# Tail of the first attention layer: order of the last PSUM turns, and split of the final LayerNorm scale into two chunk pairs

A Trainium2 kernel in raw Bass, reviewed for correctness before it was run.

## The reference

~~~python
import numpy as np
import jax
import jax.numpy as jnp
def _softmax(x, axis=-1):
    return jax.nn.softmax(x, axis=axis)
def _gelu(x):
    return jax.nn.gelu(x, approximate=True)
def _silu(x):
    return jax.nn.silu(x)
def _sigmoid(x):
    return jax.nn.sigmoid(x)
def _layernorm(x, axis=-1, eps=1e-05):
    m = jnp.mean(x, axis=axis, keepdims=True)
    v = jnp.var(x, axis=axis, keepdims=True)
    return (x - m) / jnp.sqrt(v + eps)
def _scatter_add(tgt, idx, src, axis=0):
    return tgt.at[idx].add(src)
def _segment_sum(src, seg, n):
    return jax.ops.segment_sum(src, seg, n)
kernel_name = 'mk_seq_preln_d2_jaxref_r8_d79041'
def setup_inputs(seed: int=0):
    np.random.seed(seed)
    _w = jnp.asarray
    def _L0_attn_setup():
        import jax, jax.numpy as jnp
        import numpy as np
        N_HEADS = 16
        WINDOW = 128
        EPS = 1e-06
        NEG_INF = -1e+30
        def _l2norm(t):
            n = jnp.sqrt(jnp.sum(t * t, axis=-1, keepdims=True))
            return t / jnp.maximum(n, EPS)
        key = jax.random.key(seed)
        ks = jax.random.split(key, 5)
        B, T, D = (2, 256, 128)
        scale = 1.0 / np.sqrt(D)
        return {'x': jax.random.normal(ks[0], (B, T, D), dtype=jnp.float32), 'Wq': jax.random.normal(ks[1], (D, D), dtype=jnp.float32) * scale, 'Wk': jax.random.normal(ks[2], (D, D), dtype=jnp.float32) * scale, 'Wv': jax.random.normal(ks[3], (D, D), dtype=jnp.float32) * scale, 'Wo': jax.random.normal(ks[4], (D, D), dtype=jnp.float32) * scale}
    _L0_attn_in = _L0_attn_setup()
    def _L0_ffn_setup():
        import jax, jax.numpy as jnp
        import numpy as np
        S, B, H, I, E = (64, 2, 128, 352, 8)
        key = jax.random.key(seed)
        ks = jax.random.split(key, 5)
        return {'hidden_states': jax.random.normal(ks[0], (S, B, H), dtype=jnp.float32), 'router_w': jax.random.normal(ks[1], (E, H), dtype=jnp.float32) * 0.02, 'gate_w': jax.random.normal(ks[2], (E, I, H), dtype=jnp.float32) * 0.02, 'up_w': jax.random.normal(ks[3], (E, I, H), dtype=jnp.float32) * 0.02, 'down_w': jax.random.normal(ks[4], (E, H, I), dtype=jnp.float32) * 0.02}
    _L0_ffn_in = _L0_ffn_setup()
    def _L1_attn_setup():
        import jax, jax.numpy as jnp
        import numpy as np
        H = 16
        DH = 64
        M = 32
        ITERS = 6
        K = 13
        def moore_penrose_inverse(a, iters=ITERS):
            a_abs = jnp.abs(a)
            col = a_abs.sum(axis=-1)
            row = a_abs.sum(axis=-2)
            z = jnp.swapaxes(a, -1, -2) / (jnp.max(col) * jnp.max(row))
            I = jnp.eye(a.shape[-1], dtype=a.dtype)
            for _ in range(iters):
                az = a @ z
                z = 0.25 * z @ (13 * I - az @ (15 * I - az @ (7 * I - az)))
            return z
        key = jax.random.key(seed)
        k1, k2, k3, k4 = jax.random.split(key, 4)
        b, n, dim = (4, 512, 128)
        inner = H * DH
        x = jax.random.normal(k1, (b, n, dim), dtype=jnp.float32)
        w_qkv = jax.random.normal(k2, (dim, 3 * inner), dtype=jnp.float32) * 0.02
        w_conv = jax.random.normal(k3, (H, 1, K, 1), dtype=jnp.float32) * 0.1
        w_fc = jax.random.normal(k4, (inner, dim), dtype=jnp.float32) * 0.02
        b_fc = jnp.zeros((dim,), dtype=jnp.float32)
        return {'x': x, 'w_qkv': w_qkv, 'w_conv': w_conv, 'w_fc': w_fc, 'b_fc': b_fc}
    _L1_attn_in = _L1_attn_setup()
    def _L1_ffn_setup():
        import jax, jax.numpy as jnp
        import numpy as np
        DIM = 128
        INTER = 64
        E = 8
        TOP_K = 2
        ROUTE_SCALE = 1.0
        key = jax.random.key(seed)
        ks = jax.random.split(key, 8)
        s_d = 1.0 / np.sqrt(DIM)
        s_f = 1.0 / np.sqrt(INTER)
        x = jax.random.normal(ks[0], (2, 256, DIM), dtype=jnp.float32)
        gate_w = jax.random.uniform(ks[1], (E, DIM), jnp.float32, -s_d, s_d)
        wg = jax.random.uniform(ks[2], (E, INTER, DIM), jnp.float32, -s_d, s_d)
        wu = jax.random.uniform(ks[3], (E, INTER, DIM), jnp.float32, -s_d, s_d)
        wd = jax.random.uniform(ks[4], (E, DIM, INTER), jnp.float32, -s_f, s_f)
        sg = jax.random.uniform(ks[5], (INTER, DIM), jnp.float32, -s_d, s_d)
        su = jax.random.uniform(ks[6], (INTER, DIM), jnp.float32, -s_d, s_d)
        sd = jax.random.uniform(ks[7], (DIM, INTER), jnp.float32, -s_f, s_f)
        return {'x': x, 'gate_w': gate_w, 'wg': wg, 'wu': wu, 'wd': wd, 'sg': sg, 'su': su, 'sd': sd}
    _L1_ffn_in = _L1_ffn_setup()
    _d = {'L0_attn_x': _L0_attn_in['x'], 'L0_attn_Wq': _L0_attn_in['Wq'], 'L0_attn_Wk': _L0_attn_in['Wk'], 'L0_attn_Wv': _L0_attn_in['Wv'], 'L0_attn_Wo': _L0_attn_in['Wo'], 'L0_ffn_router_w': _L0_ffn_in['router_w'], 'L0_ffn_gate_w': _L0_ffn_in['gate_w'], 'L0_ffn_up_w': _L0_ffn_in['up_w'], 'L0_ffn_down_w': _L0_ffn_in['down_w'], 'L1_attn_w_qkv': _L1_attn_in['w_qkv'], 'L1_attn_w_conv': _L1_attn_in['w_conv'], 'L1_attn_w_fc': _L1_attn_in['w_fc'], 'L1_attn_b_fc': _L1_attn_in['b_fc'], 'L1_ffn_gate_w': _L1_ffn_in['gate_w'], 'L1_ffn_wg': _L1_ffn_in['wg'], 'L1_ffn_wu': _L1_ffn_in['wu'], 'L1_ffn_wd': _L1_ffn_in['wd'], 'L1_ffn_sg': _L1_ffn_in['sg'], 'L1_ffn_su': _L1_ffn_in['su'], 'L1_ffn_sd': _L1_ffn_in['sd']}
    _x0 = _d['L0_attn_x']
    _d['L0_attn_x'] = jax.random.normal(jax.random.fold_in(jax.random.key(seed), 1), (1, 2048, 128), dtype=_x0.dtype)
    del _x0
    return _d
def reference(L0_attn_x, L0_attn_Wq, L0_attn_Wk, L0_attn_Wv, L0_attn_Wo, L0_ffn_router_w, L0_ffn_gate_w, L0_ffn_up_w, L0_ffn_down_w, L1_attn_w_qkv, L1_attn_w_conv, L1_attn_w_fc, L1_attn_b_fc, L1_ffn_gate_w, L1_ffn_wg, L1_ffn_wu, L1_ffn_wd, L1_ffn_sg, L1_ffn_su, L1_ffn_sd):
    def _L0_attn_ref(x, Wq, Wk, Wv, Wo):
        import jax, jax.numpy as jnp
        import numpy as np
        N_HEADS = 16
        WINDOW = 128
        EPS = 1e-06
        NEG_INF = -1e+30
        def _l2norm(t):
            n = jnp.sqrt(jnp.sum(t * t, axis=-1, keepdims=True))
            return t / jnp.maximum(n, EPS)
        B, T, D = x.shape
        H, hd = (N_HEADS, D // N_HEADS)
        def proj(W):
            return jnp.einsum('btd,ed->bte', x, W).reshape(B, T, H, hd).transpose(0, 2, 1, 3)
        q = _l2norm(proj(Wq))
        k = _l2norm(proj(Wk))
        v = proj(Wv)
        attn = jnp.einsum('bhqd,bhkd->bhqk', q, k)
        pos = jnp.arange(T)
        rel = pos[None, :] - pos[:, None]
        mask = (rel < 0) | (rel >= WINDOW)
        base = jnp.linspace(0.0, 1.0, H, dtype=x.dtype)
        slopes = jnp.power(jnp.asarray(2.0, x.dtype), -(8.0 * base))
        alibi = -jnp.abs(rel).astype(x.dtype)[None, :, :] * slopes[:, None, None]
        bias = jnp.where(mask[None, :, :], jnp.asarray(NEG_INF, x.dtype), alibi)
        attn = jax.nn.softmax(attn + bias[None], axis=-1)
        out = jnp.einsum('bhqk,bhkd->bhqd', attn, v)
        out = out.transpose(0, 2, 1, 3).reshape(B, T, D)
        return jnp.einsum('btd,ed->bte', out, Wo)
    def _L0_ffn_ref(hidden_states, router_w, gate_w, up_w, down_w):
        import jax, jax.numpy as jnp
        import numpy as np
        S, B, H, I, E = (64, 2, 128, 352, 8)
        router_logits = jnp.einsum('sbh,eh->sbe', hidden_states, router_w)
        routing_indices = jnp.argmax(router_logits, axis=-1)
        out = jnp.zeros_like(hidden_states)
        for e in range(E):
            mask = (routing_indices == e)[..., None]
            xe = jnp.where(mask, hidden_states, 0.0)
            g = jnp.einsum('sbh,ih->sbi', xe, gate_w[e])
            u = jnp.einsum('sbh,ih->sbi', xe, up_w[e])
            ye = jnp.einsum('sbi,hi->sbh', jax.nn.silu(g) * u, down_w[e])
            out = out + jnp.where(mask, ye, 0.0)
        return out
    def _L1_attn_ref(x, w_qkv, w_conv, w_fc, b_fc):
        import jax, jax.numpy as jnp
        import numpy as np
        H = 16
        DH = 64
        M = 32
        ITERS = 6
        K = 13
        def moore_penrose_inverse(a, iters=ITERS):
            a_abs = jnp.abs(a)
            col = a_abs.sum(axis=-1)
            row = a_abs.sum(axis=-2)
            z = jnp.swapaxes(a, -1, -2) / (jnp.max(col) * jnp.max(row))
            I = jnp.eye(a.shape[-1], dtype=a.dtype)
            for _ in range(iters):
                az = a @ z
                z = 0.25 * z @ (13 * I - az @ (15 * I - az @ (7 * I - az)))
            return z
        b, n, dim = x.shape
        scale = DH ** (-0.5)
        qkv = x @ w_qkv
        q, k, v = jnp.split(qkv, 3, axis=-1)
        split_heads = lambda t: t.reshape(b, n, H, DH).transpose(0, 2, 1, 3)
        q, k, v = (split_heads(q) * scale, split_heads(k), split_heads(v))
        l = n // M
        q_l = q.reshape(b, H, M, l, DH).sum(axis=3) / l
        k_l = k.reshape(b, H, M, l, DH).sum(axis=3) / l
        sim1 = jnp.einsum('bhid,bhjd->bhij', q, k_l)
        sim2 = jnp.einsum('bhid,bhjd->bhij', q_l, k_l)
        sim3 = jnp.einsum('bhid,bhjd->bhij', q_l, k)
        attn1 = jax.nn.softmax(sim1, axis=-1)
        attn2 = jax.nn.softmax(sim2, axis=-1)
        attn3 = jax.nn.softmax(sim3, axis=-1)
        attn2_inv = moore_penrose_inverse(attn2)
        out = attn1 @ attn2_inv @ (attn3 @ v)
        res = jax.lax.conv_general_dilated(out, w_conv, window_strides=(1, 1), padding=((K // 2, K // 2), (0, 0)), feature_group_count=H, dimension_numbers=('NCHW', 'OIHW', 'NCHW'))
        out = out + res
        out = out.transpose(0, 2, 1, 3).reshape(b, n, H * DH)
        out = out @ w_fc + b_fc
        return out
    def _L1_ffn_ref(x, gate_w, wg, wu, wd, sg, su, sd):
        import jax, jax.numpy as jnp
        import numpy as np
        DIM = 128
        INTER = 64
        E = 8
        TOP_K = 2
        ROUTE_SCALE = 1.0
        B, S, D = x.shape
        xf = x.reshape(-1, D)
        N = xf.shape[0]
        scores = jax.nn.softmax(xf @ gate_w.T, axis=-1)
        _, idx = jax.lax.top_k(scores, TOP_K)
        weights = jnp.take_along_axis(scores, idx, axis=-1) * ROUTE_SCALE
        cw = jnp.zeros((N, E), dtype=xf.dtype)
        cw = cw.at[jnp.arange(N)[:, None], idx].add(weights)
        g = jnp.einsum('nd,efd->nef', xf, wg)
        u = jnp.einsum('nd,efd->nef', xf, wu)
        h = jax.nn.silu(g) * u
        y = jnp.einsum('nef,edf->ned', h, wd)
        routed = jnp.einsum('ned,ne->nd', y, cw)
        shared = jax.nn.silu(xf @ sg.T) * (xf @ su.T) @ sd.T
        return (routed + shared).reshape(B, S, D)
    x = L0_attn_x
    x = x + _L0_attn_ref(_layernorm(x, axis=-1), L0_attn_Wq, L0_attn_Wk, L0_attn_Wv, L0_attn_Wo)
    x = x + _L0_ffn_ref(_layernorm(x, axis=-1), L0_ffn_router_w, L0_ffn_gate_w, L0_ffn_up_w, L0_ffn_down_w)
    x = x + _L1_attn_ref(_layernorm(x, axis=-1), L1_attn_w_qkv, L1_attn_w_conv, L1_attn_w_fc, L1_attn_b_fc)
    x = x + _L1_ffn_ref(_layernorm(x, axis=-1), L1_ffn_gate_w, L1_ffn_wg, L1_ffn_wu, L1_ffn_wd, L1_ffn_sg, L1_ffn_su, L1_ffn_sd)
    return x
_drawn_inputs = setup_inputs
def setup_inputs(seed=0):
    import zlib
    import numpy as np
    out = dict(_drawn_inputs(seed))
    spreads = {'L1_attn_b_fc': (0.0, 0.1)}
    factors = {'L0_ffn_router_w': 6.327,
     'L0_ffn_gate_w': 6.025,
     'L0_ffn_up_w': 5.964,
     'L0_ffn_down_w': 5.977,
     'L1_attn_w_qkv': 8.0,
     'L1_attn_w_conv': 8.0,
     'L1_attn_w_fc': 8.0,
     'L1_ffn_gate_w': 6.249,
     'L1_ffn_wg': 5.493,
     'L1_ffn_wu': 5.4,
     'L1_ffn_wd': 5.325,
     'L1_ffn_sg': 8.0,
     'L1_ffn_su': 8.0,
     'L1_ffn_sd': 8.0}
    for name, (base, spread) in spreads.items():
        noise = np.random.default_rng([zlib.crc32(name.encode()), seed]).standard_normal(out[name].shape)
        drawn = base * np.exp(spread * noise) if base else spread * noise
        out[name] = jnp.asarray(drawn.astype(out[name].dtype))
    for name, factor in factors.items():
        out[name] = (out[name] * factor).astype(out[name].dtype)
    return out
~~~

## The kernel before

This version passed the check below.

Parts that the change does not touch are left out, as marked.

~~~python
from contextlib import ExitStack
import concourse.bass as bass
from concourse import mybir
ALU = mybir.AluOpType
ACT = mybir.ActivationFunctionType
AX = mybir.AxisListType.X
F32 = mybir.dt.float32
BF16 = mybir.dt.bfloat16
I32 = mybir.dt.int32
NT = 16
NS = 32
NTS = 23
NSTRIP = 64
NW = 18
NFILL = 12
class Sems:
    def __init__(self, nc, ctx):
        self.nc, self.ctx, self.by_name = nc, ctx, {}
    def __getitem__(self, name):
        if name not in self.by_name:
            self.by_name[name] = self.ctx.enter_context(self.nc.semaphore("s_" + name))
        return self.by_name[name]
# ... lines 23 to 37 left out
class Memory:
    def __init__(self, nc, ctx):
        def sb(name, words, parts=128, dt=F32):
            return ctx.enter_context(nc.sbuf_tensor(name, [parts, words], dt))
        self.xs = nc.dram_tensor("xs", (9 * 2048, 131), F32, kind="Internal").ap()
        self.ys = nc.dram_tensor("ys", (2048 + NTS * 128, 130), F32, kind="Internal").ap()
        self.xs_fill = self.xs.rearrange("(p k) d -> p (k d)", p=128)
        self.ys_v = self.ys[0:2048, :].rearrange("(c p) d -> p c d", p=128)
        PSA = self.PSA = ctx.enter_context(nc.psum_tensor("ps", [128, 4096], F32))
        PS = self.PS = [PSA[:, 512 * i:512 * i + 512] for i in range(8)]
        X = self.X = sb("X", 16 * 139)
        XN = self.XN = sb("XN", 2048)
        XNT = self.XNT = sb("XNT", 2048)
        RA = self.RA = sb("RA", 16384)
        RB = self.RB = sb("RB", 8192)
        RC = self.RC = sb("RC", NS * 8 * 18 + 16)
        RD = self.RD = sb("RD", 4096)
        RE = self.RE = sb("RE", 4096)
        RP = self.RP = sb("RP", 6144)
# ... lines 57 to 65 left out
        self.mv = sb("mv", 32)
        self.sd = sb("sd", 16)
        self.sd0 = sb("sd0", 16)
        self.rs = sb("rs", 16)
        self.nt = sb("nt", 16)
        sm = self.sm = sb("sm", 1320)
        self.zero = sb("zero", 8)
        self.rt = sb("rt", 8)
        self.cst = sb("cst", 360)
# ... lines 75 to 81 left out
        self.mx, self.m2 = rou[:, 128:136], rou[:, 136:152]
        self.XL = X[:, :].rearrange("p (c d) -> p c d", d=139)
        self.Xv, self.LGS = self.XL[:, :, 3:131], self.XL[:, :, 131:139]
        self.XNv = XN[:, :].rearrange("p (c d) -> p c d", d=128)
        self.XNTv = XNT[:, :].rearrange("p (c d) -> p c d", d=128)
# ... lines 87 to 114 left out
        F = RP
# ... lines 116 to 136 left out
        F = RP[:, 4096:6144]
# ... lines 138 to 151 left out
        F = RP
# ... lines 153 to 155 left out
        self.pr, self.oh2, self.p2, self.cw = (F[:, 4096 + 128 * k:4224 + 128 * k] for k in range(4))
        self.rm1, self.rm2 = F[:, 4608:4624], F[:, 4624:4640]
    def cell(self, b, g, a, n):
        return self.P[b % 3][:, 480 * g + a:480 * g + a + n]
    def cells(self, b, h, n):
        return self.P[b % 3][:, 960 * h:960 * h + 960].rearrange("p (k z) -> p k z", k=2)[:, :, 0:n]
NB = 22
SERVED = {0: 1, 5: 2, 9: 3}
def strips_of(b):
    return range(3 * b, min(3 * b + 3, NSTRIP))
def last_strip(k):
    return min(8 * k + 11, NSTRIP - 1)
def ends_in(k):
    return last_strip(k) // 3
def outputs_after(b):
    return [k for k in range(8) if min(ends_in(k) + (2 if k < 5 else 1), NB - 1) == b]
ROUTED = [(0, 4), (4, 8), (8, 12), (12, 14), (14, 16)]
RANKED = {2: 0, 4: 1, 6: 2, 7: 3}
def order_of_turns():
    turns = []
    for b in range(NB + 2):
        if b < NB:
            turns.append(("scores", b))
        if b in SERVED:
            turns.append(("serve", SERVED[b]))
        if b >= 2:
            turns += [("output", k) for k in outputs_after(b - 2)]
    n = turns.index(("output", 7))
    return turns[0:n] + [("square", 0), ("output", 7), ("square", 1), ("table", 0), ("square", 2), ("square", 3)]
TURNS = order_of_turns()
PAIRS = [(kind, k, h) for kind, k in TURNS for h in range(2 if kind in ("scores", "serve") else 1)]
def pair_of(kind, k, h=0):
    return 2 * (PAIRS.index((kind, k, h)) % 3)
def wait_pair(w, kind, k, h=0):
    n = PAIRS.index((kind, k, h)) - 3
    if n >= 0:
        kind, k, h = PAIRS[n]
        if kind == "scores":
            w.wait_ge("ad", 2 * k + h + 1)
        elif kind == "output":
            w.wait_ge("x1", k + 1)
            if k in RANKED:
                w.wait_ge("ps", 3 * RANKED[k] + 1)
        elif kind == "square":
            w.wait_ge("me", 2 * k + 2)
        elif h == 0:
            w.wait_ge("qn", 2 * k + 2)
        else:
            values_made(w, k)
def finish_banks(m, b):
    if b == 0:
        return m.PS[5:8]
    k, v = pair_of("serve", b, 0), pair_of("serve", b, 1)
    return [m.PS[k], m.PS[k + 1], m.PS[v]]
def keys_made(w, b):
    if b == 0:
        w.wait_ge("kbv", 2)
# ... lines 213 to 219 left out
def out_bank(m, k):
    return m.PS[pair_of("output", k)]
def rank_bank(m, i):
    k = [k for k in RANKED if RANKED[k] == i]
    return m.PS[pair_of("output", k[0]) + 1] if k else m.PS[pair_of("table", 0)]
def count_bank(m):
    return m.PS[pair_of("table", 0) + 1]
def attention0_tensor(e, w, S, m):
    PS, ident, XNTv = m.PS, m.ident, m.XNTv
# ... lines 229 to 307 left out
    def scores(b):
# ... lines 309 to 314 left out
        for i in range(len(strips_of(b))):
# ... lines 316 to 319 left out
            for g in range(4):
                r = slice(32 * g, 32 * g + 32)
                t = e.matmul(PS[pair_of("scores", b, g // 2) + g % 2][:, 160 * i:160 * i + 160], m.KB[r, s, :, :],
                             m.QT[r, 32 * s:32 * s + 160], start=True, stop=True)
        t.then_inc(S["sc"], 1)
    def pv(s):
# ... lines 326 to 342 left out
        t.then_inc(S["pv"], 1)
    def output(k):
        wait_pair(w, "output", k)
        w.wait_ge("otn", k + 1)
        w.wait_ge("wre", 2)
# ... lines 348 to 351 left out
    def rank(i, bank):
# ... lines 353 to 358 left out
            t = e.matmul(bank[:, 8 * (d - a):8 * (b - a)].rearrange("p (c e) -> p c e", e=8), m.tri[:, 128:256],
                         m.OH[:, 8 * c:8 * c + 8].unsqueeze(1).to_broadcast([128, b - d, 8]), start=False, stop=True,
                         skip_group_check=True)
        t.then_inc(S["rk"], 1)
    def square(x):
        wait_pair(w, "square", x)
        w.wait_ge("ldw1", 48)
        lhs, rhs = (m.WqT, m.WkT) if x < 2 else (m.WkT, m.WqT)
        for i in range(2):
            for c in range(4):
                h = 4 * c + 2 * (x % 2) + i
                t = e.matmul(PS[pair_of("square", x) + i][:, 128 * c:128 * c + 128], lhs[:, h, :], rhs[:, h, :],
                             start=True, stop=True)
            t.then_inc(S["mp2"], 1)
    for b in range(NB + 2):
        if b < NB:
            scores(b)
        if b in SERVED:
            serve(SERVED[b])
        if b >= 2:
            for s in strips_of(b - 2):
                pv(s)
            for k in outputs_after(b - 2):
                if k == 7:
                    square(0)
                output(k)
                if k in RANKED:
                    rank(RANKED[k], rank_bank(m, RANKED[k]))
    square(1)
    wait_pair(w, "table", 0)
    rank(4, rank_bank(m, 4))
    for c in range(16):
        t = e.matmul(count_bank(m)[:, 0:8], m.tri[:, 128:256], m.OH[:, 8 * c:8 * c + 8], start=c == 0, stop=c == 15)
    t.then_inc(S["rk"], 1)
    square(2)
    square(3)
def attention0_vector(e, w, S, m):
    X, PS = m.Xv, m.PS
    def norm0(b):
        f = slice(4 * b, 4 * b + 4)
        w.wait_ge(f"ldx{b}", 16)
        for c in range(4 * b, 4 * b + 4):
            e.bn_stats(m.st[:, 6 * c:6 * c + 6], X[:, c, :]).then_inc(S["bn0"], 1)
        for c in range(4 * b, 4 * b + 4):
            w.wait_ge("bn0", 4 * b + c + 1)
            e.bn_aggr(m.mv[:, 2 * c:2 * c + 2], m.st[:, 6 * c:6 * c + 6]).then_inc(S["bn0"], 1)
        w.wait_ge("bn0", 8 * b + 8)
        e.tensor_scalar(m.sd0[:, f], m.var[:, f, 1], 1e-5, None, ALU.add).then_inc(S["va"], 1)
        w.wait_ge("sq", b + 1)
        e.reciprocal(m.rs[:, f], m.sd0[:, f]).then_inc(S["rs"], 1)
        w.wait_ge("rs", b + 1)
        for c in range(4 * b, 4 * b + 4):
            e.tensor_scalar(m.XNv[:, c, :], X[:, c, :], m.mv[:, 2 * c:2 * c + 1], m.rs[:, c:c + 1],
                            ALU.subtract, ALU.mult).then_inc(S["xn0"], 1)
    def roots(b):
        f = slice(128 * b, 128 * b + 128)
        w.wait_ge("nrm", b + 1)
        e.tensor_scalar(m.RN[:, f], m.RN[:, f], 1e-6, None, ALU.max).then_inc(S["rn"], 1)
        w.wait_ge("rn", 2 * b + 1)
        e.reciprocal(m.RN[:, f], m.RN[:, f]).then_inc(S["rn"], 1)
    def normal(b):
        q = slice(128 + 512 * b, 640 + 512 * b)
        bank = finish_banks(m, b)
        w.wait_ge("qkc", 4 * b + 4)
# ... lines 423 to 428 left out
    def values():
        w.wait_ge("mv", 1)
        w.wait_ge("zvb", 2)
        for h in range(2):
            r = slice(32 * h, 32 * h + 32)
            e.tensor_copy(m.VB[r, 0:16, :, 8 * h:8 * h + 8], finish_banks(m, 0)[2][r, :].rearrange(
                "p (t g d) -> p t g d", g=4, d=8)).then_inc(S["vbv"], 1)
    def logits_in(b):
        f = slice(4 * b, 4 * b + 4)
        w.wait_ge("lxm", b + 1)
        w.wait_ge("sq", b + 1)
        e.tensor_tensor(m.LGS[:, 4 * b:4 * b + 4, :], PS[b % 2][:, 0:32].rearrange("p (c x) -> p c x", x=8), over(m.sd0[:, f], 8),
                        ALU.mult).then_inc(S["lx"], 1)
# ... lines 442 to 453 left out
    for h in range(2):
        e.tensor_scalar(m.KB[:, 0:16, h, :], m.KN.rearrange("p (t k) -> p t k", k=32), m.hmask[:, h:h + 1], None,
                        ALU.mult).then_inc(S["kbv"], 1)
    values()
# ... lines 458 to 461 left out
    w.wait_ge("ldr", 16)
    e.tensor_copy(m.XL[:, :, 0], m.cst[:, 320:336]).then_inc(S["cps"], 1)
    w.wait_ge("ldt0", 16)
    e.tensor_copy(m.tri[:, :], m.trif).then_inc(S["cps"], 1)
# ... lines 466 to 475 left out
        e.tensor_tensor(out.rearrange("p k (i c) -> p k i c", i=n), bank.rearrange("p k (i c) -> p k i c", i=n),
                        bias.unsqueeze(2).to_broadcast([128, 2, n, 160]), ALU.add).then_inc(S["ad"], 1)
    def normed(k):
        ev = m.EV[k % 2]
        w.wait_ge("evo", k + 1)
        e.transpose(m.TS, ev[:, 256:512]).then_inc(S["dn"], 1)
        w.wait_ge("dn", 3 * k + 1)
        e.reciprocal(m.RS.rearrange("p (j h) -> p j h", h=4),
                     m.TS.rearrange("p (j h r) -> p j h r", h=4, r=8)[:, :, :, 0]).then_inc(S["dn"], 1)
        w.wait_ge("dn", 3 * k + 2)
        if k:
            w.wait_ge("otn", k)
        e.transpose(m.RT, m.RS.rearrange("p (j h) -> p j h", h=4).unsqueeze(3).to_broadcast([128, 8, 4, 8])
                    ).then_inc(S["dn"], 1)
        if k >= 5:
            divided(e, w, S, m, k)
    def finished(k):
        w.wait_ge("mwo", k + 1)
        w.wait_ge("lx", 4)
        e.tensor_tensor(m.XL[:, 2 * k:2 * k + 2, 3:139], out_bank(m, k)[:, 0:272].rearrange("p (z d) -> p z d", z=2),
                        m.XL[:, 2 * k:2 * k + 2, 3:139], ALU.add).then_inc(S["x1"], 1)
    def stats(k):
        w.wait_ge("x1", k + 1)
        for c in (2 * k, 2 * k + 1):
            e.bn_stats(m.st[:, 6 * c:6 * c + 6], X[:, c, :]).then_inc(S["bn1"], 1)
        for c in (2 * k, 2 * k + 1):
            w.wait_ge("bn1", 2 * k + c + 1)
            e.bn_aggr(m.XL[:, c, 1:3], m.st[:, 6 * c:6 * c + 6]).then_inc(S["bn1"], 1)
    w8 = m.cst[:, 0:8]
    def choose(i):
        a, b = ROUTED[i]
        n = b - a
        val = e3(m.val[:, 0:8 * n])
        w.wait_ge("x1", b // 2)
        w.wait_ge("ldr", 16)
        e.tensor_reduce(m.mx[:, 0:n], m.LGS[:, a:b, :], AX, ALU.max).then_inc(S["oh"], 1)
        w.wait_ge("oh", 5 * i + 1)
        e.tensor_tensor(val, m.LGS[:, a:b, :], over(m.mx[:, 0:n], 8), ALU.is_equal).then_inc(S["oh"], 1)
        w.wait_ge("oh", 5 * i + 2)
        e.tensor_tensor(val, val, w8.unsqueeze(1).to_broadcast([128, n, 8]), ALU.mult).then_inc(S["oh"], 1)
        w.wait_ge("oh", 5 * i + 3)
        e.tensor_reduce(m.m2[:, a:b], val, AX, ALU.max).then_inc(S["oh"], 1)
        w.wait_ge("oh", 5 * i + 4)
        e.tensor_tensor(e3(m.OH[:, 8 * a:8 * b]), w8.unsqueeze(1).to_broadcast([128, n, 8]), over(m.m2[:, a:b], 8),
                        ALU.is_equal).then_inc(S["oh"], 1)
    def place(i):
        a, b = ROUTED[i]
        n = b - a
        w.wait_ge("rk", i + 1)
        e.tensor_tensor(e3(m.pl[:, 0:8 * n]), e3(rank_bank(m, i)[:, 0:8 * n]), e3(m.OH[:, 8 * a:8 * b]),
                        ALU.mult).then_inc(S["ps"], 1)
        w.wait_ge("ps", 3 * i + 1)
        e.tensor_reduce(m.mx[:, 4:4 + n], e3(m.pl[:, 0:8 * n]), AX, ALU.add).then_inc(S["ps"], 1)
        w.wait_ge("ps", 3 * i + 2)
        e.scalar_tensor_tensor(m.POS[:, a:b], m.m2[:, a:b], 2048.0, m.mx[:, 4:4 + n], ALU.mult,
                               ALU.add).then_inc(S["ps"], 1)
    for kind, b in TURNS:
        if kind == "scores":
            biased(b, 0)
            biased(b, 1)
            if b in SERVED:
                normal(SERVED[b])
            for k in range(7):
                if ends_in(k) + 2 == b:
                    normed(k)
        elif kind == "output":
            if b == 7:
                normed(7)
            finished(b)
            if b < 7:
                stats(b)
            if b in RANKED:
                place(RANKED[b])
            for i in range(5):
                if ROUTED[i][1] == 2 * b + 2:
                    choose(i)
    stats(7)
    w.wait_ge("bn1", 32)
    e.tensor_scalar(m.sd[:, 12:16], m.XL[:, 12:16, 2], 1e-5, None, ALU.add).then_inc(S["va"], 1)
    place(4)
    w.wait_ge("sq", 5)
    e.reciprocal(m.XL[:, 12:16, 2], m.sd[:, 12:16]).then_inc(S["rs"], 1)
    w.wait_ge("rs", 5)
    e.scalar_tensor_tensor(m.XL[:, 12:16, 1], m.XL[:, 12:16, 1], -1.0, m.XL[:, 12:16, 2], ALU.mult,
                           ALU.mult).then_inc(S["nm1"], 1)
def divided(e, w, S, m, k):
    w.wait_ge("dn", 3 * k + 3)
    if k >= 2:
        w.wait_ge("mwo", k - 1)
    e.tensor_tensor(m.OTN[k % 2], m.EV[k % 2][:, 0:256], m.RT, ALU.mult).then_inc(S["otn"], 1)
def newton_step(e, w, S, m, a, b, k, name, base, after, value):
    x, y, u = m.sd[:, a:b], m.rs[:, a:b], m.nt[:, a:b]
    if k == 0:
        w.wait_ge(after, value)
        e.tensor_scalar(x, m.var[:, a:b, 1], 1e-5, None, ALU.add).then_inc(S[name], 1)
        return
    w.wait_ge(name, base + k)
    if k == 1:
        e.tensor_scalar(y.bitcast(I32), x.bitcast(I32), -0.5, float(0x5f3759df), ALU.mult, ALU.add).then_inc(S[name], 1)
    elif k % 3 == 2:
        e.scalar_tensor_tensor(u, y, -0.5, x, ALU.mult, ALU.mult).then_inc(S[name], 1)
    elif k % 3 == 0:
        e.tensor_tensor(u, u, y, ALU.mult).then_inc(S[name], 1)
    else:
        e.scalar_tensor_tensor(y, u, 1.5, y, ALU.add, ALU.mult).then_inc(S[name], 1)
def attention0_scalar(e, w, S, m):
    PS = m.PS
    def root(b):
        f = slice(4 * b, 4 * b + 4)
        w.wait_ge("va", b + 1)
        e.activation(m.sd0[:, f], m.sd0[:, f], ACT.Sqrt).then_inc(S["sq"], 1)
    def turned0(b):
        w.wait_ge("tp0", b + 1)
        e.activation(m.XNT[:, 512 * b:512 * b + 512], PS[b % 2], ACT.Copy).then_inc(S["ev0"], 1)
    def projected(b, z):
        f = slice(512 * z, 512 * z + 512)
        w.wait_ge("mqk", 2 * b + z + 1)
        e.activation(m.QK[b][:, f], PS[2 + z], ACT.Copy).then_inc(S["qkc"], 1)
# ... lines 594 to 596 left out
    def roots(b):
        w.wait_ge("ssq", 2 * b + 2)
        e.activation(m.RN[:, 128 * b:128 * b + 128], PS[4][:, 0:128], ACT.Sqrt).then_inc(S["nrm"], 1)
    def values(b, heads):
        bank = finish_banks(m, b)[2]
        w.wait_ge("mv", b + 1)
        w.wait_ge("zvb", 2)
        for h in heads:
            r = slice(32 * h, 32 * h + 32)
            e.activation(m.VB[r, 16 * b:16 * b + 16, :, 8 * h:8 * h + 8],
                         bank[r, :].rearrange("p (t g d) -> p t g d", g=4, d=8), ACT.Copy).then_inc(S["vba"], 1)
# ... lines 608 to 634 left out
    roots(3)
    w.wait_ge("zr", 1)
    e.activation(m.RC[:, 4544:4545], m.zero[:, 0:1], ACT.Exp).then_inc(S["wexp"], 1)
    def weights(b, h):
        v = m.cells(b, h, 160 * len(strips_of(b)))
        w.wait_ge("ad", 2 * b + h + 1)
        e.activation(v, v, ACT.Exp).then_inc(S["exp"], 1)
    def out(k):
        w.wait_ge("pv", last_strip(k) + 1)
        if k >= 2:
            w.wait_ge("otn", k - 1)
        e.activation(m.EV[k % 2], sum_bank(m, k), ACT.Copy).then_inc(S["evo"], 1)
    def square(x):
        for i in range(2):
            w.wait_ge("mp2", 2 * x + i + 1)
            e.activation(m.MM[x // 2][:, 2 * (x % 2) + i, :, :], PS[pair_of("square", x) + i].rearrange(
                "p (c d) -> p c d", c=4), ACT.Copy).then_inc(S["me"], 1)
    for kind, b in TURNS:
        if kind == "scores":
            weights(b, 0)
            for k in range(7):
                if ends_in(k) + 2 == b:
                    out(k)
            weights(b, 1)
        elif kind == "serve":
            if b == 3:
                w.wait_ge("xsz", 16 * NFILL)
            values(b, range(4))
    out(7)
    w.wait_ge("pv", NSTRIP)
    square(0)
    w.wait_ge("zr", 1)
    e.activation(m.nt[:, 0:1], m.zero[:, 0:1], ACT.Sqrt).then_inc(S["wexp"], 1)
    w.wait_ge("va", 5)
    e.activation(m.sd[:, 12:16], m.sd[:, 12:16], ACT.Sqrt).then_inc(S["sq"], 1)
    for x in range(1, 4):
        square(x)
def attention0_gpsimd(e, w, S, m):
    def wide(b):
        w.wait_ge("rn", 2 * b + 2)
        w.wait_ge("rnx", 2 * b)
        for z in range(2):
            a = 128 * b + 64 * z
            e.tensor_copy(m.RNX[:, 512 * z:512 * z + 512].rearrange("p (h d) -> p h d", d=8),
                          over(m.RN[:, a:a + 64], 8)).then_inc(S["rnw"], 1)
    def keys(b):
        w.wait_ge("qn", 2 * b + 2)
        w.wait_ge("ldc", 16)
        for h in range(4) if b else (3,):
            e.tensor_scalar(m.KB[:, 16 * b:16 * b + 16, h, :], m.KN.rearrange("p (t k) -> p t k", k=32),
                            m.hmask[:, h:h + 1], None, ALU.mult).then_inc(S["kbd"], 1)
    e.memset(m.zero[:, :], 0.0).then_inc(S["zr"], 1)
    e.memset(m.RA[:, 10240:16384], 0.0).then_inc(S["zvb"], 1)
    def norm(g):
        f = slice(4 * g, 4 * g + 4)
        x, y, u = m.sd[:, f], m.rs[:, f], m.nt[:, f]
        w.wait_ge("bn1", 16 * g // 2 + 8)
        e.tensor_scalar(x, m.XL[:, f, 2], 1e-5, None, ALU.add).then_inc(S["np"], 1)
        w.wait_ge("np", 16 * g + 1)
        e.tensor_scalar(y.bitcast(I32), x.bitcast(I32), -0.5, float(0x5f3759df), ALU.mult, ALU.add).then_inc(S["np"], 1)
        for k in range(3):
            w.wait_ge("np", 16 * g + 4 * k + 2)
            e.tensor_tensor(u, y, y, ALU.mult).then_inc(S["np"], 1)
            w.wait_ge("np", 16 * g + 4 * k + 3)
            e.tensor_tensor(u, u, x, ALU.mult).then_inc(S["np"], 1)
            w.wait_ge("np", 16 * g + 4 * k + 4)
            e.tensor_scalar(u, u, -0.5, 1.5, ALU.mult, ALU.add).then_inc(S["np"], 1)
            w.wait_ge("np", 16 * g + 4 * k + 5)
            e.tensor_tensor(m.XL[:, f, 2] if k == 2 else y, y, u, ALU.mult).then_inc(S["np"], 1)
        w.wait_ge("np", 16 * g + 14)
        e.tensor_tensor(u, m.XL[:, f, 1], m.XL[:, f, 2], ALU.mult).then_inc(S["np"], 1)
        w.wait_ge("np", 16 * g + 15)
        e.tensor_scalar(m.XL[:, f, 1], u, -1.0, None, ALU.mult).then_inc(S["np"], 1)
    def scatter(i):
        w.wait_ge("ps", 3 * i + 3)
        w.wait_ge("xsz", 16 * NFILL)
        w.wait_ge("cps", 1)
        for c in range(*ROUTED[i]):
            if c < 12:
                w.wait_ge("np", 16 * (c // 4) + 16)
            else:
                w.wait_ge("nm1", 1)
            e.indirect_dma_start(out=m.xs, out_offset=bass.IndirectOffsetOnAxis(ap=m.POS[:, c:c + 1], axis=0),
                                 in_=m.XL[:, c, 0:131], in_offset=None).then_inc(S["scat"], 16)
    wide(0)
    keys(0)
    wide(1)
    keys(1)
    wide(2)
    divided(e, w, S, m, 0)
    keys(2)
    wide(3)
    divided(e, w, S, m, 1)
    keys(3)
    divided(e, w, S, m, 2)
    norm(0)
    divided(e, w, S, m, 3)
    scatter(0)
    divided(e, w, S, m, 4)
    norm(1)
    scatter(1)
    norm(2)
    for i in range(2, 5):
        scatter(i)
GROUPS = (NTS + 3) // 4
def loaded(n):
    return 32 * (n // 8) + (32 if n | 1 < NTS else 16)
ROW_MADE, EID_MADE = 9, 11
def group_size(g):
    return min(4, NTS - 4 * g)
# ... lines 745 to 796 left out
APPLY = "avavavavavavavav"
def experts0_vector(e, w, S, m):
    PS = m.PS
# ... lines 800 to 823 left out
    w.wait_ge("tb", 10)
    e.tensor_scalar(m.EID, m.ends, 7.0, None, ALU.min).then_inc(S["tb"], 1)
    for k in range(2):
        e.memset(m.H[k][:, 352:384], 0.0).then_inc(S["hz"], 1)
# ... lines 828 to 833 left out
        e.scalar_tensor_tensor(u, v, 0.0, m.cst[:, 336 + n:336 + n + k], ALU.is_equal, ALU.mult).then_inc(S["idc"], 1)
        w.wait_ge("idc", 2 * g + 1)
        e.scalar_tensor_tensor(m.ID[:, n:n + k], v, -1.0, u, ALU.add, ALU.add).then_inc(S["idc"], 1)
    def up(n):
        w.wait_ge("sg", n + 1)
        w.wait_ge("hz", 2)
        w.wait_ge("ht", n - 1)
        e.tensor_tensor(m.H[n % 2][:, 0:352], m.SG[n % 2], PS[4 + n % 2][:, 0:352], ALU.mult).then_inc(S["hh"], 1)
    def result(n):
        Y = m.Y[n % 4]
        w.wait_ge("dd", n + 1)
        if n >= 4:
            w.wait_ge(f"yst{n % 4}", 16 * (n // 4))
        e.tensor_tensor(Y[:, 2:130], PS[7][:, 0:128], m.XS[:, n % 8, 3:131], ALU.add).then_inc(S["ye"], 1)
        w.wait_ge("ye", n + 1)
        e.bn_stats(m.st[:, 6 * (n % 4):6 * (n % 4) + 6], Y[:, 2:130]).then_inc(S["bs2"], 1)
        w.wait_ge("bs2", n + 1)
        e.bn_aggr(Y[:, 0:2], m.st[:, 6 * (n % 4):6 * (n % 4) + 6]).then_inc(S["ba2"], 1)
    for n in range(NTS + 3):
        if n < NTS and n % 4 == 0:
            places(n)
        if 1 <= n <= NTS:
            up(n - 1)
        if n >= 3:
            result(n - 3)
    for g in range(4):
        w.wait_ge(f"gat{g}", 16)
    e.tensor_scalar(m.sd[:, :], m.XL[:, :, 2], 1e-5, None, ALU.add).then_inc(S["va"], 1)
    w.wait_ge("sq", 6)
    e.reciprocal(m.rs[:, :], m.sd[:, :]).then_inc(S["rs"], 1)
    w.wait_ge("rs", 6)
    e.scalar_tensor_tensor(m.nt[:, :], m.XL[:, :, 1], -1.0, m.rs[:, :], ALU.mult, ALU.mult).then_inc(S["nb"], 1)
    for d in range(16):
        if APPLY[d] == "v":
            e.tensor_scalar(m.XNv[:, d, :], m.Xv[:, d, :], m.XL[:, d, 1:2], m.rs[:, d:d + 1],
                            ALU.subtract, ALU.mult).then_inc(S["xn2v"], 1)
    w.wait_ge("lmk", 16)
    e.tensor_copy(m.XB, PS[4][:, 0:32]).then_inc(S["xb"], 1)
def experts0_scalar(e, w, S, m):
    PS = m.PS
    def turned(n):
        w.wait_ge("trx", n + 1)
        w.wait_ge("gu", n - 1)
        e.activation(m.XT[n % 2], PS[0][:, 0:128], ACT.Copy).then_inc(S["xe"], 1)
    def gate(n):
        w.wait_ge("gu", n + 1)
        w.wait_ge("hh", n - 1)
        e.activation(m.SG[n % 2], PS[2 + n % 2][:, 0:352], ACT.Silu).then_inc(S["sg"], 1)
    def hidden(n):
        w.wait_ge("ht", n + 1)
        w.wait_ge("dd", n - 1)
        e.activation(m.HT[n % 2], PS[6][:, 0:384], ACT.Copy).then_inc(S["he"], 1)
    def normed(n):
        w.wait_ge(f"ldxs{n % 8 // 2}", loaded(n))
        w.wait_ge("trx", n - 1)
        e.activation(m.XH[n % 2], m.XS[:, n % 8, 3:131], ACT.Identity, bias=m.XS[:, n % 8, 1:2],
                     scale=m.XS[:, n % 8, 2:3]).then_inc(S["xh"], 1)
    normed(0)
    for n in range(NTS + 2):
        if n < NTS:
            turned(n)
        if n + 1 < NTS:
            normed(n + 1)
        if 1 <= n <= NTS:
            gate(n - 1)
        if n >= 2:
            hidden(n - 2)
    w.wait_ge("sg", NTS)
    e.activation(m.nt[:, 0:1], m.zero[:, 0:1], ACT.Sqrt).then_inc(S["warm"], 1)
    w.wait_ge("va", 6)
    e.activation(m.sd[:, :], m.sd[:, :], ACT.Sqrt).then_inc(S["sq"], 1)
    w.wait_ge("nb", 1)
    for d in range(16):
        if APPLY[d] == "a":
            e.activation(m.XNv[:, d, :], m.Xv[:, d, :], ACT.Identity, bias=m.nt[:, d:d + 1],
                         scale=m.rs[:, d:d + 1]).then_inc(S["xn2a"], 1)
    for g in range(4):
        w.wait_ge("tp2", g + 1)
        e.activation(m.XNT[:, 512 * g:512 * g + 512], PS[g], ACT.Copy).then_inc(S["ev2"], 1)
def experts0_gpsimd(e, w, S, m):
    for n in range(NTS):
        if n == NTS - 8:
            w.wait_ge("ldt", 48)
            e.tensor_tensor(m.TZ[:, :, 6:134], m.TZ[:, :, 6:134], m.ident.unsqueeze(1).to_broadcast([128, 16, 128]),
                            ALU.add).then_inc(S["tz"], 1)
        w.wait_ge("ba2", n + 1)
        w.wait_ge("idc", 2 * (n // 4) + 2)
        e.indirect_dma_start(out=m.ys, out_offset=bass.IndirectOffsetOnAxis(ap=m.ID[:, n:n + 1], axis=0),
                             in_=m.Y[n % 4], in_offset=None).then_inc(S[f"yst{n % 4}"], 16)
    for d in range(16):
        w.wait_ge("xn2a", sum(APPLY[x] == "a" for x in range(d + 1)))
        w.wait_ge("xn2v", sum(APPLY[x] == "v" for x in range(d + 1)))
        w.wait_ge("ldt", 48)
        e.tensor_tensor(m.Xv[:, d, :], m.Xv[:, d, :], m.bfc[:, :], ALU.add).then_inc(S["xbias"], 1)
def window(x):
    a = 116 * x if x < 17 else 1920
    lo = 0 if x == 0 else 6 if x < 17 else 58
    return a, lo, 128 if x == 17 else 122
# ... lines 932 to 1029 left out
ORDER = last_stages()
def attention1_tensor(e, w, S, m):
    PS, ident = m.PS, m.ident
    def side(k, bank, bank2):
        for j in range(4):
            t = e.matmul(PS[bank][32 * j:32 * j + 32, :], m.XB, m.MM[k][:, j, :, :], start=True, stop=True)
        t.then_inc(S["sd"], 1)
        w.wait_ge("sde", k + 1)
        for c in range(4):
            t = e.transpose(PS[bank2][:, 128 * c:128 * c + 128], m.BT[k][:, 128 * c:128 * c + 128], ident)
        t.then_inc(S["sdt"], 1)
    def heads_mm(out, lhs, rhs):
        for h in range(16):
            j, c = h % 4, h // 4
            r, f = slice(32 * j, 32 * j + 32), slice(32 * c, 32 * c + 32)
            t = e.matmul(PS[7][r, out + 32 * c:out + 32 * c + 32], lhs[r, f], rhs[r, f], start=True, stop=True)
        t.then_inc(S["pm_"], 1)
# ... lines 1047 to 1051 left out
    for h in range(16):
        j, c = h % 4, h // 4
        t = e.matmul(PS[7][32 * j:32 * j + 32, 32 * c:32 * c + 32], m.B[:, 32 * h:32 * h + 32], m.XB, start=True,
                     stop=True)
    t.then_inc(S["sd"], 1)
    side(1, 4, 5)
    for name, c, x in ORDER:
# ... lines 1059 to 1118 left out
        elif name == "value_products":
# ... lines 1120 to 1123 left out
            for j in range(4):
                r = slice(32 * j, 32 * j + 32)
                for k in range(4):
                    t = e.matmul(PS[j][0:64, 32 * k:32 * k + 32], m.AV[r, 64 * k:64 * k + 64],
# ... lines 1128 to 1173 left out
        elif name == "turn_hidden":
            H = m.H2[c % 2]
# ... lines 1176 to 1182 left out
        elif name == "down":
# ... lines 1184 to 1186 left out
            for k in range(5):
                K = 128 if k < 4 else 64
# ... lines 1189 to 1191 left out
def attention1_vector(e, w, S, m):
    PS, sc2 = m.PS, m.sc2
    e2, a_, aT = m.e2, m.a_, m.aT
    def row(v):
        return over(v, 32)
    w.wait_ge("sd", 2)
    e.tensor_reduce(sc2[:, 0:4], c3(PS[7][:, 0:128]), AX, ALU.max).then_inc(S["p0"], 1)
    w.wait_ge("p0", 1)
# ... lines 1200 to 1202 left out
    w.wait_ge("p0", 3)
    e.reciprocal(sc2[:, 4:8], sc2[:, 8:12]).then_inc(S["p0"], 1)
    w.wait_ge("p0", 4)
    e.tensor_tensor(c3(a_), c3(e2), row(sc2[:, 4:8]), ALU.mult).then_inc(S["p0"], 1)
# ... lines 1207 to 1213 left out
    for name, c, x in ORDER:
        if name == "sums":
# ... lines 1216 to 1220 left out
            w.wait_ge("p0", 10)
            e.reciprocal(sc2[0:1, 25:26], sc2[0:1, 24:25]).then_inc(S["pz"], 1)
        elif name == "start":
            w.wait_ge("p0p", 2)
            e.tensor_copy(sc2[:, 26:27], PS[7][:, 384:385]).then_inc(S["p0"], 1)
            w.wait_ge("p0", 11)
            e.tensor_scalar(m.ZZ[0][:, 0:128], aT, sc2[:, 26:27], None, ALU.mult).then_inc(S["p0"], 1)
            e.tensor_scalar(m.ZZ[0][:, 128:256], a_, sc2[:, 26:27], None, ALU.mult).then_inc(S["pz"], 1)
        elif name == "pinv":
            z2 = m.ZZ[(c + 1) % 2]
# ... lines 1231 to 1237 left out
            elif x == 2:
                e.scalar_tensor_tensor(c3(m.T1), m.eye, 13.0, c3(p), ALU.mult, ALU.subtract).then_inc(S["pd"], 1)
                w.wait_ge("pd", 3 * c + 2)
                e.tensor_scalar(m.T3, m.T1, 0.25, None, ALU.mult).then_inc(S["pz"], 1)
            else:
                e.tensor_copy(z2[:, 0:128], p).then_inc(S["pd"], 1)
# ... lines 1244 to 1249 left out
        elif name == "turn":
# ... lines 1251 to 1256 left out
            w.wait_ge("ex3", c + 1)
            e.reciprocal(m.rec3[:, c:c + 1], m.sums3[:, c:c + 1]).then_inc(S["rc3"], 1)
        elif name == "values":
            w.wait_ge("av", c + 1)
            w.wait_ge("rc3", c + 1)
            e.tensor_scalar(m.AV[:, 64 * c:64 * c + 64], PS[4][:, 0:64], m.rec3[:, c:c + 1], None,
                            ALU.mult).then_inc(S["ave"], 1)
        elif name == "scores":
# ... lines 1265 to 1271 left out
        elif name == "weights":
# ... lines 1273 to 1276 left out
            w.wait_ge("at1", c - 3)
            e.reciprocal(m.R1_[c % 4], m1).then_inc(S["rec"], 1)
        elif name == "output_products":
            w.wait_ge("zt", 5)
# ... lines 1281 to 1292 left out
        elif name == "norm":
            if x < 11:
                newton_step(e, w, S, m, 4 * c, 4 * c + 4, x, "nw", 11 * c, "ba2", NTS + 4 * c + 4)
            else:
                d = 4 * c + x - 11
                w.wait_ge("nw", 11 * c + 11)
                e.tensor_scalar(m.XNv[:, d, :], m.Xv[:, d, :], m.mv[:, 2 * d:2 * d + 1], m.rs[:, d:d + 1],
                                ALU.subtract, ALU.mult).then_inc(S["xn3"], 1)
        elif name == "router":
            router_step(e, w, S, m, c, x)
        elif name == "up":
            SG, H = m.SG2[c % 2], m.H2[c % 2]
# ... lines 1305 to 1316 left out
def router_step(e, w, S, m, z, k):
    f = slice(64 * z, 64 * z + 64)
    a, b = m.rm1[:, 8 * z:8 * z + 8], m.rm2[:, 8 * z:8 * z + 8]
    lg, pr, oh, p2, cw = m.PS[7][:, 128 + 64 * z:192 + 64 * z], m.pr[:, f], m.oh2[:, f], m.p2[:, f], m.cw[:, f]
# ... lines 1321 to 1335 left out
    if k == 3:
        i = e.reciprocal(b, a)
    elif k == 4:
        i = e.tensor_tensor(e3(pr), e3(pr), over(b, 8), ALU.mult)
# ... lines 1340 to 1360 left out
def attention1_scalar(e, w, S, m):
    PS = m.PS
    def side(k, bank, bank2, dst):
        w.wait_ge("sd", 2 * k + 1)
        e.activation(m.BT[k], PS[bank], ACT.Copy, scale=1.0 / 512).then_inc(S["sde"], 1)
        w.wait_ge("sdt", k + 1)
# ... lines 1367 to 1371 left out
    for name, c, x in ORDER:
# ... lines 1373 to 1411 left out
        elif name == "up":
            SG = m.SG2[c % 2]
# ... lines 1414 to 1433 left out
def loads(e, w, S, m, t):
# ... lines 1435 to 1480 left out
    for g in range(4):
        e.dma_start(m.XL[:, 4 * g:4 * g + 4, 1:131], m.ys_v[:, 4 * g:4 * g + 4, :]).then_inc(S[f"gat{g}"], 16)
    a = 0
    for n in (3, 7, 11, 14, 15):
# ... lines 1485 to 1488 left out
def build(nc, t, out):
    with ExitStack() as ctx:
        S = Sems(nc, ctx)
# ... lines 1492 to 1521 left out
def layouts(inputs):
# ... lines 1523 to 1529 left out
    con[:, 0:128] = np.eye(128)
    con[:, 128:144] = p[:, None] // 8 == np.arange(16)[None]
    con[:, 144:148] = (p // 8 % 4)[:, None] == np.arange(4)[None]
    con[:, 148:180] = p[:, None] // 32 == np.arange(32)[None] // 8
    con[:, 180:308] = np.eye(128) - 1 / 128
    t["con"] = con
# ... lines 1536 to 1539 left out
    slopes = np.power(f32(2.0), -(f32(8.0) * np.linspace(0.0, 1.0, 16, dtype=f32))).astype(f32)
    rel = 128 + (p % 32)[:, None] - np.arange(160)[None]
    head = 4 * (np.arange(6) % 4)[None] + (p // 32)[:, None]
    bias = -slopes[head][:, :, None] * rel[:, None].astype(f32)
    t["bias"] = np.where(((rel >= 0) & (rel < 128))[:, None], bias, f32(-1e30)).astype(f32).reshape(128, 960)
    gu = np.concatenate([a["L0_ffn_gate_w"], a["L0_ffn_up_w"]], 1)
    t["gu"] = gu.transpose(2, 0, 1).reshape(128, 8 * 704)
# ... lines 1547 to 1550 left out
    cst = np.zeros((128, 360), f32)
    cst[:, 320:336] = np.arange(128)[:, None] + 128 * np.arange(16)[None] + 1
    cst[:, 336:359] = np.arange(128)[:, None] + 128 * np.arange(NTS)[None] + 2049
    e = np.arange(8)
    cst[:, 192:256] = 128.0 * (e[None] <= e[:, None]).reshape(64)
    cst[:, 256:258] = np.arange(2)[None] == (np.arange(128) // 64)[:, None]
    cst[:, 32:160] = 1
    cst[:, 160:192] = np.arange(32)[None] == (p % 32)[:, None]
    cst[:, 0:8] = 8 - np.arange(8)
    cst[:, 8:31] = 128 * np.arange(23)
# ... lines 1561 to 1565 left out
    t["wf"] = a["L1_attn_w_fc"].reshape(16, 64, 128).transpose(1, 0, 2)
    t["bfc"] = np.broadcast_to(a["L1_attn_b_fc"][None], (128, 128))
    tz = np.zeros((128, 16, 140), f32)
    for k in range(13):
        tz[p, :, p + 12 - k] = a["L1_attn_w_conv"][:, 0, k, 0][None]
    t["tz"] = tz
    t["w3"] = np.concatenate([a["L1_ffn_wg"].reshape(512, 128).T, a["L1_ffn_wu"].reshape(512, 128).T,
# ... lines 1573 to 1579 left out
def kernel(**inputs):
# ... lines 1581 to 1584 left out
    t = {k: nc.dram_tensor(f"in_{k}", v.shape, mybir.dt.from_np(v.dtype), kind="ExternalInput").ap()
         for k, v in arrays.items()}
    out = nc.dram_tensor("out_0", (2048, 128), F32, kind="ExternalOutput").ap()
# ... lines 1588 to 1591 left out
~~~

## The change

The change shortens the path from the last attention outputs to the scatter of rows to experts. The rank and count matmuls ("table") now run right after output 7, ahead of three of the four weight-product "squares". The normalisation of chunks 12 to 15 is split into pairs (`spread`, `root1`, `scaled`), so chunks 12 and 13 are ready while output 7 is still being made. The square-root table is also loaded before `out(7)`, so that load is off the critical path.

~~~diff
--- before.py
+++ after.py
@@ -180,9 +180,9 @@
             turns.append(("serve", SERVED[b]))
         if b >= 2:
             turns += [("output", k) for k in outputs_after(b - 2)]
     n = turns.index(("output", 7))
-    return turns[0:n] + [("square", 0), ("output", 7), ("square", 1), ("table", 0), ("square", 2), ("square", 3)]
+    return turns[0:n] + [("square", 0), ("output", 7), ("table", 0), ("square", 1), ("square", 2), ("square", 3)]
 TURNS = order_of_turns()
 PAIRS = [(kind, k, h) for kind, k in TURNS for h in range(2 if kind in ("scores", "serve") else 1)]
 def pair_of(kind, k, h=0):
     return 2 * (PAIRS.index((kind, k, h)) % 3)
@@ -383,16 +383,15 @@
                     square(0)
                 output(k)
                 if k in RANKED:
                     rank(RANKED[k], rank_bank(m, RANKED[k]))
-    square(1)
     wait_pair(w, "table", 0)
     rank(4, rank_bank(m, 4))
     for c in range(16):
         t = e.matmul(count_bank(m)[:, 0:8], m.tri[:, 128:256], m.OH[:, 8 * c:8 * c + 8], start=c == 0, stop=c == 15)
     t.then_inc(S["rk"], 1)
-    square(2)
-    square(3)
+    for x in range(1, 4):
+        square(x)
 def attention0_vector(e, w, S, m):
     X, PS = m.Xv, m.PS
     def norm0(b):
         f = slice(4 * b, 4 * b + 4)
@@ -500,8 +499,17 @@
             e.bn_stats(m.st[:, 6 * c:6 * c + 6], X[:, c, :]).then_inc(S["bn1"], 1)
         for c in (2 * k, 2 * k + 1):
             w.wait_ge("bn1", 2 * k + c + 1)
             e.bn_aggr(m.XL[:, c, 1:3], m.st[:, 6 * c:6 * c + 6]).then_inc(S["bn1"], 1)
+    def spread(k):
+        w.wait_ge("bn1", 4 * k + 4)
+        e.tensor_scalar(m.sd[:, 2 * k:2 * k + 2], m.XL[:, 2 * k:2 * k + 2, 2], 1e-5, None, ALU.add).then_inc(S["va"], 1)
+    def scaled(k):
+        c = slice(2 * k, 2 * k + 2)
+        w.wait_ge("sq", k - 1)
+        e.reciprocal(m.XL[:, c, 2], m.sd[:, c]).then_inc(S["rs"], 1)
+        w.wait_ge("rs", k - 1)
+        e.scalar_tensor_tensor(m.XL[:, c, 1], m.XL[:, c, 1], -1.0, m.XL[:, c, 2], ALU.mult, ALU.mult).then_inc(S["nm1"], 1)
     w8 = m.cst[:, 0:8]
     def choose(i):
         a, b = ROUTED[i]
         n = b - a
@@ -540,25 +548,23 @@
                     normed(k)
         elif kind == "output":
             if b == 7:
                 normed(7)
+                scaled(6)
             finished(b)
             if b < 7:
                 stats(b)
+            if b == 6:
+                spread(6)
             if b in RANKED:
                 place(RANKED[b])
             for i in range(5):
                 if ROUTED[i][1] == 2 * b + 2:
                     choose(i)
     stats(7)
-    w.wait_ge("bn1", 32)
-    e.tensor_scalar(m.sd[:, 12:16], m.XL[:, 12:16, 2], 1e-5, None, ALU.add).then_inc(S["va"], 1)
+    spread(7)
     place(4)
-    w.wait_ge("sq", 5)
-    e.reciprocal(m.XL[:, 12:16, 2], m.sd[:, 12:16]).then_inc(S["rs"], 1)
-    w.wait_ge("rs", 5)
-    e.scalar_tensor_tensor(m.XL[:, 12:16, 1], m.XL[:, 12:16, 1], -1.0, m.XL[:, 12:16, 2], ALU.mult,
-                           ALU.mult).then_inc(S["nm1"], 1)
+    scaled(7)
 def divided(e, w, S, m, k):
     w.wait_ge("dn", 3 * k + 3)
     if k >= 2:
         w.wait_ge("mwo", k - 1)
@@ -659,15 +665,19 @@
         elif kind == "serve":
             if b == 3:
                 w.wait_ge("xsz", 16 * NFILL)
             values(b, range(4))
+    def root1(k):
+        f = slice(2 * k, 2 * k + 2)
+        w.wait_ge("va", k - 1)
+        e.activation(m.sd[:, f], m.sd[:, f], ACT.Sqrt).then_inc(S["sq"], 1)
+    w.wait_ge("zr", 1)
+    e.activation(m.nt[:, 12:13], m.zero[:, 0:1], ACT.Sqrt).then_inc(S["wexp"], 1)
     out(7)
+    root1(6)
     w.wait_ge("pv", NSTRIP)
     square(0)
-    w.wait_ge("zr", 1)
-    e.activation(m.nt[:, 0:1], m.zero[:, 0:1], ACT.Sqrt).then_inc(S["wexp"], 1)
-    w.wait_ge("va", 5)
-    e.activation(m.sd[:, 12:16], m.sd[:, 12:16], ACT.Sqrt).then_inc(S["sq"], 1)
+    root1(7)
     for x in range(1, 4):
         square(x)
 def attention0_gpsimd(e, w, S, m):
     def wide(b):
@@ -712,9 +722,9 @@
         for c in range(*ROUTED[i]):
             if c < 12:
                 w.wait_ge("np", 16 * (c // 4) + 16)
             else:
-                w.wait_ge("nm1", 1)
+                w.wait_ge("nm1", c // 2 - 5)
             e.indirect_dma_start(out=m.xs, out_offset=bass.IndirectOffsetOnAxis(ap=m.POS[:, c:c + 1], axis=0),
                                  in_=m.XL[:, c, 0:131], in_offset=None).then_inc(S["scat"], 16)
     wide(0)
     keys(0)
@@ -858,11 +868,11 @@
             result(n - 3)
     for g in range(4):
         w.wait_ge(f"gat{g}", 16)
     e.tensor_scalar(m.sd[:, :], m.XL[:, :, 2], 1e-5, None, ALU.add).then_inc(S["va"], 1)
-    w.wait_ge("sq", 6)
+    w.wait_ge("sq", 7)
     e.reciprocal(m.rs[:, :], m.sd[:, :]).then_inc(S["rs"], 1)
-    w.wait_ge("rs", 6)
+    w.wait_ge("rs", 7)
     e.scalar_tensor_tensor(m.nt[:, :], m.XL[:, :, 1], -1.0, m.rs[:, :], ALU.mult, ALU.mult).then_inc(S["nb"], 1)
     for d in range(16):
         if APPLY[d] == "v":
             e.tensor_scalar(m.XNv[:, d, :], m.Xv[:, d, :], m.XL[:, d, 1:2], m.rs[:, d:d + 1],
@@ -899,9 +909,9 @@
         if n >= 2:
             hidden(n - 2)
     w.wait_ge("sg", NTS)
     e.activation(m.nt[:, 0:1], m.zero[:, 0:1], ACT.Sqrt).then_inc(S["warm"], 1)
-    w.wait_ge("va", 6)
+    w.wait_ge("va", 7)
     e.activation(m.sd[:, :], m.sd[:, :], ACT.Sqrt).then_inc(S["sq"], 1)
     w.wait_ge("nb", 1)
     for d in range(16):
         if APPLY[d] == "a":
~~~

## The check

The check is the build for the chip, then a run in the instruction-level simulator with its race detector on. The run must end, and the outputs must be finite and agree with the reference within bounds. The ways it can end:

A. it passes
B. a data race: two accesses to the same memory (SBUF, PSUM or DRAM) that nothing orders, a PSUM bank conflict among them
C. a semaphore race: a wait that different increments can meet, or an increment or clear that is not ordered with a wait and can change what the wait sees
D. deadlock or hang: instructions wait on each other for ever, whether the build finds the cycle, the simulator stops, or the run times out
E. NaN or inf turns up in an output or on the way
F. wrong values: finite, but they differ from the reference by more than the check allows
G. a read of memory that was never written or still holds another tile's data, or an access out of bounds
H. the build refuses the kernel: no space, an operand or instruction that the hardware rules do not allow, or a check of the builder such as low-precision accumulation
I. the chip stops the program with an error

## The review, before the run

**PSUM pair rotation (highest risk).** `PAIRS` holds 44 scores entries, 6 serve entries and outputs 0 to 6 before the tail. Output 6 is therefore index 56. The new tail follows, with banks from `2 * (index % 3)`:
- square 0: 57, banks 0 and 1
- output 7: 58, banks 2 and 3
- table: 59, banks 4 and 5
- square 1: 60, banks 0 and 1
- square 2: 61, banks 2 and 3
- square 3: 62, banks 4 and 5

Each turn must wait for the readers of the turn three places earlier:
- Table waits for output 6: `x1` ≥ 7 and `ps` ≥ 7. Safe.
- Square 1 waits for square 0: `me` ≥ 2. Safe.
- Square 2 waits for output 7: `x1` ≥ 8 and `ps` ≥ 10. Safe, since rank 3 in bank 3 is read by the op that makes `ps` 10.
- Square 3 waits for the table. `wait_pair` has no "table" case. `("table", 0, 0)` falls to `elif h == 0: w.wait_ge("qn", 2 * k + 2)`, which is `qn` ≥ 2. The query/key normalisation met that long before.

In the old order the table was index 60 and square 3 followed square 1 (`me` ≥ 4). No later pair turn reused the table's banks, so the fall-through was never reached.

Now square 3 writes all 512 columns of banks 4 and 5 with `start=True`. Bank 4 holds rank 4, which `place(4)` reads on the vector engine after `rk` ≥ 5. Bank 5 holds the counts from `count_bank`, to be consumed when the expert table is built.

Other edges into the tensor engine do not help. Before square 3 its latest waits on the vector engine are `oh` for rank 4, `x1` ≥ 8 and `ps` ≥ 10. The read in `place(4)` is what raises `ps` to 13. It comes after `choose(4)`, `stats(7)` and `spread(7)`, and the tensor engine waits for none of those after `choose(4)`. `me` ≥ 2 comes from the scalar engine's `square(0)`, which runs before `root1(7)`. `ldw1` is a load.

The matmul write and the vector read of bank 4 are therefore unordered, and the tensor engine has no wait for a read of bank 5 either. Squares 1 and 2 may give enough delay for the values to survive, but that is timing and not order. The Trainium skill's PSUM page also makes a TensorE write beside a VectorE read of one bank and quadrant a collision.

**Semaphore counts.** `va` is 4 from `norm0`, then 5 and 6 from `spread`, then 7 in the experts. `sq` and `rs` follow the same sequence. The waits `k - 1` give 5 and 6, and the later waits were raised to 7. `bn1` ≥ 28 and 32 match four increments per output. `nm1` ≥ `c // 2 - 5` gives 1 for chunks 12 and 13, and 2 for 14 and 15. All safe.

**Deadlock.** `scaled(6)` needs `root1(6)`, which needs `out(7)` (`pv` 64) and `spread(6)` from the previous output turn. `root1(7)` needs `spread(7)`, which needs output 7, rank 3 and `choose(4)`. The tensor engine reaches rank 3 without waiting for `root1`. No cycle.

**SBUF.** The table warm-up now writes `nt[:, 12:13]`, clear of GpSimd's `norm`, which uses columns 0 to 11. The `sd` pairs 12:14 and 14:16 are disjoint from `norm`. The scatter of each of chunks 12 to 15 waits for its own pair's `nm1`.

**Numerics and legality.** Same formulas on narrower slices. The last Exp precedes the Sqrt warm-up in the scalar stream. No new operand form.

Least trust: `wait_pair(w, "square", 3)`, whose predecessor is now the table.

A 4%, B 89%, C 1%, D 1%, E 0.5%, F 3%, G 0.5%, H 0.5%, I 0.5%.

Forecast: B.

## The result

The version failed with a data race.

~~~text
PsumBankConflict: PSUM bank conflict (core 0): PE WRITE(ps) and the earlier DVE READ(ps) both use PSUM bank 4, partitions 0-31, and nothing orders them: the earlier instruction is DVE instruction #237 and engine PE is only synchronized with DVE instructions through #231. Two engines may not access one 2048-byte PSUM bank within the same 32-partition quadrant at the same time, reads included and whether or not their bytes overlap (here partitions 0-127 on DVE and 0-127 on PE): the bank is one single-ported RAM per partition and the hardware does not arbitrate. On trn2 the NEFF runs to completion and NRT reports TRAINIUM_NC_ERROR_TYPE_PSUM_COLLISION (NRT_EXEC_COMPLETED_WITH_ERR, code 1004), a colliding read can return corrupted data and a colliding Activation or DVE write is mostly dropped; measured for every pairing of a PE write, an Activation read or write and a DVE read or write in one block, clean across quadrants and across banks. Order the two with a semaphore wait, or put them on different banks. (neuron-cc's scheduler fences such pairs, in a pass concourse does not run; Tile serializes the accesses to each PSUM bank.)
Prior Instruction I-5271 : DVE TensorTensor wait:S[s_rk]>=5 out=[dt.float32@rou_set+96:[[152, 128], [1, 16]]] in=[dt.float32@ps_set+2048:[[4096, 128], [1, 16]], dt.bfloat16@rou_set+112:[[304, 128], [1, 16]]] op=AluOpType.mult  update:S[s_ps]++1
Current Instruction I-2073 :  PE Matmult out=[dt.float32@ps_set+2048:[[4096, 128], [1, 128]]] in=[dt.float32@RB_set+3328:[[8192, 64], [1, 128]], dt.float32@RB_set+5376:[[8192, 64], [1, 128]]] start_tensor_calc=True stop_tensor_calc=True tile_size=(64, 128) tile_position=(0, 0) 
~~~

## The repair

A later version passed the same check. Against the failing version:

~~~diff
--- before.py
+++ after.py
@@ -192,18 +192,21 @@
         kind, k, h = PAIRS[n]
         if kind == "scores":
             w.wait_ge("ad", 2 * k + h + 1)
         elif kind == "output":
             w.wait_ge("x1", k + 1)
             if k in RANKED:
                 w.wait_ge("ps", 3 * RANKED[k] + 1)
         elif kind == "square":
             w.wait_ge("me", 2 * k + 2)
+        elif kind == "table":
+            w.wait_ge("ps", 13)
+            w.wait_ge("tb", 1)
         elif h == 0:
             w.wait_ge("qn", 2 * k + 2)
         else:
             values_made(w, k)
 def finish_banks(m, b):
     if b == 0:
         return m.PS[5:8]
     k, v = pair_of("serve", b, 0), pair_of("serve", b, 1)
     return [m.PS[k], m.PS[k + 1], m.PS[v]]
~~~

## Why

The fault lies in the new turn order together with a wait helper that has no case for one kind of turn. The changed line puts `("table", 0)` directly after `("output", 7)`.

`pair_of` gives a turn its banks as `2 * (PAIRS.index((kind, k, h)) % 3)`. There are 44 scores entries, 6 serve entries and outputs 0 to 6, so square 0 is entry 57. The tail then runs:
- output 7: 58
- table: 59
- square 1: 60
- square 2: 61
- square 3: 62

Both 59 and 62 leave remainder 2, so the table and square 3 share banks 4 and 5.

Before `square(3)` writes, `wait_pair(w, "square", 3)` looks up entry 59, which is `("table", 0, 0)`. The failing version tests for "scores", "output" and "square". The table matches none of them and reaches `elif h == 0: w.wait_ge("qn", 2 * k + 2)`. With k = 0 this is `qn` ≥ 2, a count from the query and key work that says nothing about the table's readers.

In the version before, the table was entry 60. No entry 63 exists, so this fall-through was never taken.

The message fits the count. The earlier access is a TensorTensor multiply of 16 columns at `ps_set+2048`. That is 2048 / 512 = bank 4. It waits for `s_rk` ≥ 5 and raises `s_ps`, which makes it the first operation of `place(4)`, reading the rank bank. The later access is a matmul of 128 columns at the start of bank 4. The only square placed in that bank is square 3, so this is its first matmul.

The instruction numbers agree too. DVE #237 is that read. Before it come `spread(7)` (#236) and the four operations of `stats(7)` (#232 to #235). #231 is then the last operation of `choose(4)`, and the message says PE is synchronized only through #231. Six vector instructions, the read among them, lie beyond anything PE had waited for.

The repair adds one case, and all its lines concern this fault:
- `w.wait_ge("ps", 13)` waits for the first operation of `place(4)`, since 3 · 4 + 1 = 13. That is the read in the message, so the pair is now ordered.
- `w.wait_ge("tb", 1)` waits for the first `tb` increment. Bank 5 holds the counts, and square 3 overwrites it as well.

Entry 62 is the last and the only one whose predecessor is the table, so only `square(3)` gains the waits. They are real orderings through completion counts, so the repair cures the conflict and does not merely silence it. The added waits close no cycle: `place(4)` needs the rank matmuls, which PE issues before square 3, and `scaled(7)` needs `root1(7)`, which the scalar engine runs before `square(1)`. The repaired version passed.

The evidence leaves some things open. The code that makes the first `tb` increments is among the lines left out, so it is an inference that the first one marks the last needed read of bank 5. The message names bank 4 only, and no run of a repair with `ps` alone is shown. No run shows whether the output values would have been wrong.

## On a chip

It can do harm on a chip. The Trainium skill's PSUM page says a TensorE write and a VectorE read that meet in one bank and quadrant are not arbitrated: the run ends with status 1004 and the read mostly returns wrong data, here the ranks used for row positions. Whether the two would meet in time is not shown, since squares 1 and 2 run in between and only the missing order is proved.

## The review in hindsight

The review was right, on the letter and on the place. The deciding step was to number the whole tail of `PAIRS`, take each entry's predecessor three places earlier, and ask which branch of `wait_pair` that predecessor takes. That gave "`wait_pair` has no "table" case" and the harmless `qn` ≥ 2.

It then looked for any other edge that might order the pair. Its finding that the tensor engine waits for nothing on the vector engine after `choose(4)` is what the tool reports: synchronized through #231, with the read at #237.

Some steps went beyond the printed lines. The review listed "`oh` for rank 4" among the tensor engine's waits, although the start of `rank` is left out. The #231 in the message bears the inference out. The review also named bank 5. The message does not confirm that, but the repair's wait on `tb` is consistent with it.

## What to carry to other kernels

When turns that share rotating PSUM banks are reordered, number the new list and write down for each turn which earlier turn held its banks and which waits cover every reader of those banks. A helper that picks that wait by the kind of predecessor needs a case for every kind that can now stand there; a kind that was formerly near the end of the list may never have been a predecessor. A final `elif` or `else` that catches unknown kinds can turn a missing case into a wait that was satisfied long ago.
